# A change to a kernel

A Trainium2 kernel in Tile. Each change is traced through the code before it is run; then its result is given, and at the end why.

## The inputs

From the reference program:

~~~python
kernel_name = 'mk_xattn_ffn_d2_seqx_r4_8e1316'
~~~

The reference program's inputs, by name, type and shape:

~~~text
x: float32 [16, 112, 256]
ctx_1024: float32 [16, 375, 256]
mask_1x1xSxS2_ff0: float32 [1, 1, 112, 375]
mask_BxS_bk1: bool [16, 112]
L0_xattn_wq: float32 [256, 256]
L0_xattn_wk: float32 [256, 256]
L0_xattn_wv: float32 [256, 256]
L0_xattn_wo: float32 [256, 256]
L0_ffn_wr: float32 [8, 256]
L0_ffn_w1: float32 [8, 256, 1024]
L0_ffn_b1: float32 [8, 1024]
L0_ffn_w2: float32 [8, 1024, 256]
L0_ffn_b2: float32 [8, 256]
L1_ffn_gate_w: float32 [256, 8]
L1_ffn_w1: float32 [8, 256, 1024]
L1_ffn_w2: float32 [8, 1024, 256]
L1_ffn_w3: float32 [8, 256, 1024]
~~~

## The kernel

This version passes the check below. Parts that the changes do not touch are left out, as marked.

~~~python
from contextlib import ExitStack
import concourse.bass as bass
import concourse.tile as tile
from concourse import mybir
from concourse.masks import make_identity
from concourse._compat import with_exitstack
F32 = mybir.dt.float32
I32 = mybir.dt.int32
U32 = mybir.dt.uint32
U8 = mybir.dt.uint8
AF = mybir.ActivationFunctionType
ALU = mybir.AluOpType
AX = mybir.AxisListType
PSUM = bass.MemoryType.PSUM
DRAM = bass.MemoryType.DRAM
B, S, S2, D = 16, 112, 375, 256
H, HD = 16, 16
E, F = 8, 1024
KC = D // 128
FC = F // 128
NK, KT = 3, 125
# ... lines 22 to 37 stand in the diff
EPS = 1e-5
# ... lines 39 to 45 stand in the diff
    const = ctx.enter_context(tc.tile_pool(name="const", bufs=1))
    dram = ctx.enter_context(tc.tile_pool(name="dram", bufs=1, space=DRAM))
    wpool = ctx.enter_context(tc.tile_pool(name="wpool", bufs=2))
    small = ctx.enter_context(tc.tile_pool(name="small", bufs=2))
    ident = const.tile([128, 128], F32, name="ident")
    make_identity(nc, ident)
    ones_ = const.tile([S, 128], F32, name="ones_")
    nc.gpsimd.memset(ones_, 1.0)
    ones = ones_[:, :S]
    before = const.tile([S, S], F32, name="before")
    nc.gpsimd.affine_select(
        out=before, in_=ones, pattern=[[1, S]], compare_op=ALU.is_gt, fill=0.0, base=0, channel_multiplier=-1
    )
    iota8 = const.tile([S, E], F32, name="iota8")
    nc.gpsimd.iota(iota8, pattern=[[1, E]], base=0, channel_multiplier=0, allow_small_or_imprecise_dtypes=True)
    zeros = const.tile([128, D], F32, name="zeros")
    nc.gpsimd.memset(zeros, 0.0)
    empty = const.tile([S, NJ, W - D], F32, name="empty")
    nc.gpsimd.memset(empty, 0.0)
# ... lines 65 to 70 stand in the diff
    for i, caps in enumerate((CAPS0, CAPS1)):
        for r, parts in enumerate(caps):
            nc.gpsimd.memset(caps8[:, i, r : r + 1], float(sum(parts)))
    empty1 = const.tile([128, FULL // 128], F32, name="empty1")
    nc.gpsimd.iota(
        empty1, pattern=[[128, FULL // 128]], base=T, channel_multiplier=1, allow_small_or_imprecise_dtypes=True
    )
# ... lines 78 to 84 stand in the diff
    xpool = ctx.enter_context(tc.tile_pool(name="xpool", bufs=1))
    x = xpool.tile([S, B, D], F32, tag="x", name="x")
    dest = const.tile([S, B, TOP_K], I32, name="dest")
    macc = const.tile([S, B + 1, E], F32, name="macc")
    nc.gpsimd.memset(macc[:, 0, :], 0.0)
    bias1 = const.tile([S, B], F32, name="bias1")
    wrT = const.tile([128, KC, E], F32, name="wrT")
    gw = const.tile([128, KC, E], F32, name="gw")
    b1T = const.tile([128, E, FC], F32, name="b1T")
    dest1 = const.tile([S, B, TOP_K], I32, name="dest1")
    macc1 = const.tile([S, B + 1, E], F32, name="macc1")
    nc.gpsimd.memset(macc1[:, 0, :], 0.0)
    ids0, ids1 = (const.tile([128, E], F32, name=f"ids{i}") for i in range(2))
    idn0, idn1 = (const.tile([1, E], I32, name=f"idn{i}") for i in range(2))
    over0, over1 = (const.tile([1, 1], I32, name=f"over{i}") for i in range(2))
    capof0, capof1 = (const.tile([128, E], F32, name=f"capof{i}") for i in range(2))
# ... lines 101 to 106 stand in the diff
        return src[bass.ds(e, 1)].rearrange("o r d -> (o r) d")
    def w_in(src, e, name, pool=wpool, at=None):
        t = pool.tile([128, KC, F], F32, tag="w", name=f"{name}_{e if at is None else at}")
        nc.sync.dma_start(out=t, in_=of_expert(src, e).rearrange("(k p) f -> p k f", p=128))
        return t
    def w_out(src, e, name, pool=wpool, at=None):
        t = pool.tile([128, FC, D], F32, tag="w", name=f"{name}_{e if at is None else at}")
        nc.sync.dma_start(out=t, in_=of_expert(src, e).rearrange("(k p) d -> p k d", p=128))
        return t
    def of_group(n, shape, name, dtype=F32):
        return small.tile([S, 4, *shape], dtype, tag=name, name=name, bufs=3)[:, :n]
# ... lines 118 to 144 left out
    def normed(pool, mv, rstd, j, xt, tag, bufs=2):
# ... lines 146 to 149 left out
        ps = psum.tile([128, KC, S], F32, tag=tag, name="ps_t")
# ... lines 151 to 153 left out
    def chosen(ind, n):
        num = of_group(n, [TOP_K], "num")
        nc.vector.tensor_copy(num, ind[:, :, 0:TOP_K])
        oh = of_group(n, [TOP_K, E], "oh")
        full = [S, n, TOP_K, E]
        nc.vector.tensor_tensor(
            oh,
            iota8.unsqueeze(1).unsqueeze(1).to_broadcast(full),
            num.unsqueeze(3).to_broadcast(full),
            ALU.is_equal,
        )
        return num, oh
    def choices(acc, t0, oh, n):
        m = of_group(n, [E], "m")
        nc.vector.tensor_tensor(m, oh[:, :, 0, :], oh[:, :, 1, :], ALU.add)
# ... lines 169 to 178 stand in the diff
        nc.vector.tensor_reduce(pos, pr, AX.X, ALU.add)
        return pos
    scattered = {"xg": [], "xg1": []}
    def scatter(name, slots, rows, src):
        inst = nc.gpsimd.indirect_dma_start(
            out=slots[:, :], out_offset=bass.IndirectOffsetOnAxis(ap=rows, axis=0), in_=src, in_offset=None
        ).ins
        if scattered[name]:
            tc.declare_no_dep(inst, group=name, reason="other rows")
        tc.add_to_no_dep_group(name, inst)
        scattered[name].append(inst)
    def after_scatters(name, load):
        wait_for(load.ins, scattered[name])
    def wait_for(inst, others):
        for other in others:
# ... lines 194 to 197 left out
    def add_to_tokens(name, e, total, token, y, added):
        inst = nc.gpsimd.indirect_dma_start(
            out=total[:, :], out_offset=bass.IndirectOffsetOnAxis(ap=token, axis=0), in_=y, in_offset=None,
            compute_op=ALU.add,
        ).ins
        group = f"{name}{e}"
        if added[-1]:
            tc.declare_no_dep(inst, group=group, reason="other rows")
        tc.add_to_no_dep_group(group, inst)
        wait_for(inst, added[-2])
        added[-1].append(inst)
    def tiles(rows):
# ... lines 210 to 221 stand in the diff
            more, key.unsqueeze(1).to_broadcast(full), key.unsqueeze(2).to_broadcast(full), ALU.is_gt
        )
        rank = pool.tile([128, E], F32, name="rank", bufs=1)
        nc.vector.tensor_reduce(rank, more, AX.X, ALU.add)
        at = pool.tile(full, F32, name="at", bufs=1)
        nc.vector.tensor_tensor(
            at, rank.unsqueeze(1).to_broadcast(full), order8.unsqueeze(2).to_broadcast(full), ALU.is_equal
        )
        nc.vector.tensor_tensor(more, at, order8.unsqueeze(1).to_broadcast(full), ALU.mult)
        nc.vector.tensor_reduce(ids, more, AX.X, ALU.add)
        nc.vector.tensor_copy(idn, ids[0:1, :])
        nc.vector.tensor_tensor(
            more.rearrange("p r e -> p e r"), at.rearrange("p r e -> p e r"),
            caps.unsqueeze(1).to_broadcast(full), ALU.mult,
        )
        nc.vector.tensor_reduce(capof, more.rearrange("p r e -> p e r"), AX.X, ALU.add)
        nc.vector.tensor_tensor(n, n, capof, ALU.subtract)
        nc.vector.tensor_scalar(n, n, 0.0, None, ALU.max)
        nc.vector.tensor_reduce(over, n[0:1, :], AX.X, ALU.max)
        return at
    cstack = ExitStack()
# ... lines 243 to 249 stand in the diff
    ) as ps_av:
        wq = aw.tile([128, KC, D], F32, name="wq")
        wk = aw.tile([128, KC, D], F32, name="wk")
        wv = aw.tile([128, KC, D], F32, name="wv")
        wo = aw.tile([128, KC, D], F32, name="wo")
        nmask = aw.tile([S, S2], F32, name="nmask")
        mrow = aw.tile([B, S], U8, name="mrow")
        wr_nat = ap.tile([E, D], F32, tag="xn2", name="wr_nat", bufs=6)
        b1_nat = ap.tile([E * FC, 128], F32, tag="xT", name="b1_nat", bufs=1)
        vs = [aw.tile([KT, NK, H, 2 * HD], F32, name=f"v_{i}") for i in range(2)]
# ... lines 260 to 289 left out
        load_x(8, 4)
        for b in range(6, B):
            load_c(b)
            if b == 9:
                load_x(12, 4)
        nc.sync.dma_start(
            out=xg[0:ROWS, :D].rearrange("(r p) d -> p r d", p=128),
            in_=zeros.unsqueeze(1).to_broadcast([128, ROWS // 128, D]),
# ... lines 298 to 312 stand in the diff
        )
        nc.sync.dma_start(
            out=xg1[0:FULL, D:W1].rearrange("(r p) d -> p r d", p=128), in_=empty1.unsqueeze(2)
        )
        for e in range(1, E):
            nc.sync.dma_start(out=xg1[e * FULL : (e + 1) * FULL, :], in_=xg1[0:FULL, :])
        based1 = [
            nc.sync.dma_start(
                out=yd[T : T + FULL, :].rearrange("(r p) d -> p r d", p=128),
                in_=zeros.unsqueeze(1).to_broadcast([128, FULL // 128, D]),
            ).ins
        ]
        nc.sync.dma_start(
# ... lines 326 to 331 stand in the diff
        nc.vector.tensor_copy(band, ident.rearrange("q (i p d) -> q p i d", i=4, p=2))
# ... lines 333 to 339 stand in the diff
        def context_T(b):
            for k in range(KC):
                ps = bank("ps_c")
                for c in range(NK):
                    nc.tensor.transpose(
                        ps[:, c * KT : (c + 1) * KT], c_nat[b][:, c, k * 128 : (k + 1) * 128], ident[:KT, :KT]
                    )
                if k:
                    nc.vector.tensor_copy(c_T[b][:, k, :], ps[:, :S2])
# ... lines 349 to 352 left out
                kTs[b] = ap.tile([128, KC, S2], F32, tag="kT", name="kT")
# ... lines 354 to 359 left out
        def value(b, c0, n):
# ... lines 361 to 370 left out
            nc.vector.tensor_copy(
                vs[b % 2][:, c0 : c0 + n, :, 0:HD],
                ps[:KT, : n * D].rearrange("q (c h d) -> q c h d", c=n, d=HD),
            )
        def layer_norm1(g):
            mv = small.tile([S, QB, 2], F32, tag="mv1", name="mv1")
            for j in range(QB):
                stats(mv, j, x[:, g * QB + j, :])
            xn1[g] = mv, rstd_of(mv, QB, True)
        def normed1(g):
# ... lines 381 to 387 stand in the diff
                    o = (k * QB + j) * S
                    nc.tensor.transpose(ps[:, o : o + S], xn[:, k * 128 : (k + 1) * 128], ident[:S, :S])
            nc.scalar.copy(xnT, ps[:, : KC * QB * S].rearrange("p (k s) -> p k s", k=KC))
            qTs[g] = xnT
        def query_T(g):
            xnT = qTs[g]
            qT = qTs[g] = ap.tile([128, 2, KC, QB * S], F32, tag="qT", name="qT")
            ps = bank("ps_q")
# ... lines 396 to 404 left out
        def queries_first(b):
            raw = raws.pop(b)
# ... lines 407 to 432 left out
        def normed2(b):
            mv, rstd = xn2[b]
            xn2[b] = normed(ap, mv, rstd, 0, x[:, b, :], "xn2", 6)
        def routing_T(b):
            xTs[b] = ap.tile([128, KC, S], F32, tag="xT", name="xT", bufs=1)
            ps = bank("ps_xT")
            for k in range(KC):
                nc.tensor.transpose(ps[:, k * S : (k + 1) * S], xn2[b][:, k * 128 : (k + 1) * 128], ident[:S, :S])
# ... lines 441 to 447 stand in the diff
            ps = bank("ps_l")
            for k in range(KC):
                nc.tensor.matmul(ps[:S, :E], xT[:, k, :], wrT[:, k, :], start=(k == 0), stop=(k == KC - 1))
# ... lines 451 to 500 stand in the diff
            qT, kT = qTs[b // QB], kTs[b]
            q0 = (b % QB) * S
# ... lines 503 to 515 stand in the diff
            )
            ss.append(s)
        def exps(got, i):
            nc.scalar.activation(got[2][i], got[2][i], AF.Exp, bias=got[1][:, i : i + 1], scale=-1.0)
        def turn(k, got, c):
# ... lines 521 to 527 stand in the diff
            else:
                nc.scalar.copy(aT, src)
            turned[k, c] = aT
        def weigh(k, c):
            b, n = divmod(k, NG)
            aT = turned.pop((k, c))
            if b not in avs:
                avs[b] = ps_av.tile([128, NG, S], F32, tag="av", name="av")
            for i in range(4):
# ... lines 537 to 545 left out
                raws[b] = ap.tile([128, NG, S], F32, tag="raw", name="raw", bufs=1)
                nc.scalar.copy(raws[b], avs.pop(b))
        def small_T():
            mrow_f = ap.tile([B, S], F32, tag="raw", name="mrow_f", bufs=1)
# ... lines 550 to 560 left out
        STEPS = NG * B
        beside = {}
        def put(step, place, f, *args):
            beside.setdefault((step, place), []).append((f, args))
        for b in range(B):
            if b:
# ... lines 567 to 571 left out
                if b % QB == 0:
                    put(at - 2, 0, layer_norm1, b // QB)
                    put(at - 1, 0, normed1, b // QB)
                    put(at, 2, query_n, b // QB)
                    put(at + 3, 0, query_T, b // QB)
                put(at + 3, 1, value, b, 0, 2)
            at = NG * b
            put(at + 6, 1, queries_first, b)
            put(at + 7, 2, heads_first, b)
            put(at + 8, 1, output, b)
            put(at + 9, 1, normed2, b)
# ... lines 583 to 589 stand in the diff
            put(at + 1, 2, route_b, g)
# ... lines 591 to 596 stand in the diff
            layer_norm1(0)
            normed1(0)
            context_T(0)
            key_T(0, 0)
            key_T(0, 1)
            query_n(0)
            query_T(0)
            value(0, 0, 2)
            value(0, 2, 1)
            got, was = None, None
            for step in range(max(at for at, _ in beside) + 1):
# ... lines 608 to 631 left out
                    exps(got, 2)
                place(1)
                if now:
                    exps(got, 3)
                if back:
                    weigh(step - 2, 2)
                if was:
                    turn(step - 1, was, 2)
# ... lines 640 to 646 stand in the diff
                nc.vector.tensor_tensor(
                    terms, at[:, r].unsqueeze(2).to_broadcast(full),
                    b1T.rearrange("p e k -> p k e").unsqueeze(1).to_broadcast(full), ALU.mult,
                )
                nc.vector.tensor_reduce(b1s[:, r], terms, AX.X, ALU.add)
    with tc.tile_pool(name="fp", bufs=2) as fp, tc.tile_pool(name="fw", bufs=2) as fw, tc.tile_pool(
        name="ps_ft", bufs=2, space=PSUM
    ) as ps_ft, tc.tile_pool(
        name="ps_fh", bufs=3, space=PSUM
    ) as ps_fh, tc.tile_pool(name="ps_fy", bufs=2, space=PSUM) as ps_fy:
        NT = -(-CAP // ST)
        def slots0(e, r0, rows, own=""):
            xs = fp.tile([ST, -(-rows // ST) if own else NT, W], F32, tag="xs" + own, name="xs", bufs=1 if own else 2)
            src = of_expert(xg[0:ROWS, :].rearrange("(e r) d -> e r d", e=E), e)
            full = rows // ST
            load = nc.sync.dma_start(
                out=xs[:, :full, :], in_=src[r0 : r0 + full * ST, :].rearrange("(j p) d -> p j d", p=ST)
            )
            after_scatters("xg", load)
            if rows > full * ST:
                load = nc.sync.dma_start(out=xs[: rows - full * ST, full, :], in_=src[r0 + full * ST : r0 + rows, :])
                after_scatters("xg", load)
            b2 = fp.tile([ST, D], F32, tag="b2" + own, name="b2", bufs=1 if own else 2)
            of = slice(e, e + 1) if isinstance(e, int) else bass.ds(e, 1)
            nc.sync.dma_start(out=b2, in_=a["L0_ffn_b2"][of, :].to_broadcast([ST, D]))
            return xs, b2
        def turned0(xs, rows, own=""):
            xsT = fp.tile([128, KC, rows if own else CAP], F32, tag="xsT" + own, name="xsT", bufs=1 if own else 2)
            for j, m in tiles(rows):
                ps = ps_ft.tile([128, KC, ST], F32, tag="t", name="ps_t")
                for k in range(KC):
                    nc.tensor.transpose(ps[:, k, :m], xs[:m, j, k * 128 : (k + 1) * 128], ident[:m, :m])
                nc.vector.tensor_copy(xsT[:, :, j * ST : j * ST + m], ps[:, :, :m])
            return xsT
        def parts(rows):
            full = rows // ST
            return [(ST, slice(0, full))] + ([(rows % ST, slice(full, full + 1))] if rows % ST else [])
        def weights_of(xs, rows, number, own=""):
            gate = fp.tile([ST, NT], F32, tag="gate" + own, name="gate", bufs=3)
            token = fp.tile([ST, NT], I32, tag="token" + own, name="token", bufs=3)
            for m, j in parts(rows):
                i = xs[:m, j, :]
                nc.vector.scalar_tensor_tensor(gate[:m, j], i[:, :, D + 2], number(m), i[:, :, D + 1], ALU.is_equal, ALU.mult)
                nc.vector.tensor_tensor(gate[:m, j], gate[:m, j], i[:, :, D], ALU.add)
                nc.vector.tensor_copy(token[:m, j], i[:, :, D + 3])
            return gate, token
        def hidden0(xsT, w1, bias, j0, n):
            made.append(n)
            if len(made) % 2:
                hT = fp.tile([128, FC, 512], F32, tag="hT", name="hT", bufs=1)
            else:
                hT = xpool.tile([128, FC, 512], F32, tag="x", name="hT")
            for f in range(FC):
                ps = ps_fh.tile([128, 512], F32, tag="h", name="ps_h")
                for k in range(KC):
                    nc.tensor.matmul(
                        ps[:, :n],
                        w1[:, k, f * 128 : (f + 1) * 128],
                        xsT[:, k, j0 * ST : j0 * ST + n],
                        start=(k == 0),
                        stop=(k == KC - 1),
                    )
# ... lines 709 to 717 stand in the diff
                for f in range(FC):
                    nc.tensor.matmul(
                        ps[:m], hT[:, f, j * ST : j * ST + m], w2[:, f, :], start=(f == 0), stop=(f == FC - 1)
                    )
                y = fp.tile([ST, D], F32, tag="y", name="y", bufs=4)
                nc.vector.tensor_tensor(y[:m], ps[:m], b2[:m], ALU.add)
                nc.vector.tensor_scalar(y[:m], y[:m], gate[:m, j0 + j : j0 + j + 1], None, ALU.mult)
                rows = token[:m, j0 + j : j0 + j + 1]
                if at is None:
                    add = nc.gpsimd.indirect_dma_start(
                        out=xd[:, :], out_offset=bass.IndirectOffsetOnAxis(ap=rows, axis=0), in_=y[:m], in_offset=None,
                        compute_op=ALU.add,
                    ).ins
# ... lines 731 to 748 stand in the diff
                pending = None
                too_many = nc.values_load(over0[0:1, 0:1], min_val=0, max_val=CAP)
                with tc.If(too_many > 0):
# ... lines 752 to 769 stand in the diff
                n0 += n
        result0(*pending)
    with tc.tile_pool(name="bp", bufs=2) as bp, tc.tile_pool(name="ps_bs", bufs=2, space=PSUM) as ps_bs, tc.tile_pool(
        name="ps_bt", bufs=3, space=PSUM
    ) as ps_bt, tc.tile_pool(name="ps_bo", bufs=2, space=PSUM) as ps_bo, tc.tile_pool(
        name="ps_bl", bufs=1, space=PSUM
    ) as ps_bl:
        x = xpool.tile([S, B, D], F32, tag="x", name="x")
        for t0, n in LOADS:
            load = nc.sync.dma_start(
                out=x[:, t0 : t0 + n, :], in_=xd[t0 * S : (t0 + n) * S, :].rearrange("(b s) d -> s b d", s=S)
            )
            wait_for(load.ins, added[-1])
        mv3s, norm3, xn3, qTs, ss, aTs, pos_ = ({} for _ in range(7))
        mv4s, norm4, xn4, xT4, psl, ms = ({} for _ in range(6))
        group_of = {b: g for g, (t0, n) in enumerate(GROUPS) for b in range(t0, t0 + n)}
# ... lines 786 to 788 left out
        oh = bp.tile([S, B, TOP_K, E], F32, name="oh_all", bufs=1)
        num = bp.tile([S, B, TOP_K], F32, name="num_all", bufs=1)
        def scaled(mv, n, pool, name):
            rstd = rstd_of(mv, n, pool)
            shift = bp.tile([S, n], F32, tag=f"{name}{n}", name=name, bufs=3)
# ... lines 794 to 799 left out
        def rows(at, j, b, tag, bufs):
            rstd, shift = at
# ... lines 802 to 839 left out
        def turn(b):
# ... lines 841 to 844 left out
            aT = bp.tile([KT, NK, S], F32, tag="aT", name="aT", bufs=3)
            nc.scalar.copy(aT, ps[:KT, : NK * S].rearrange("k (c s) -> k c s", c=NK))
            aTs[b] = aT, sm
        def weigh(b):
            aT, sm = aTs.pop(b)
# ... lines 850 to 886 left out
        def route_a(g):
# ... lines 888 to 894 left out
            full = [S, n, TOP_K, E]
# ... lines 896 to 902 left out
        def route_b(g):
            t0, n = GROUPS[g]
            t = slice(t0, t0 + n)
            pos = places(ps_bl, "l", macc1, t0, oh[:, t], ms.pop(g), n)
# ... lines 907 to 910 left out
        def multipliers():
            full = [S, B, TOP_K, E]
# ... lines 913 to 927 left out
            info = bp.tile([S, B, 4], F32, name="info1", bufs=1)
# ... lines 929 to 933 left out
        def put(step, place, f, *args):
            beside.setdefault((step, place), []).append((f, args))
        for b in range(4, B):
            put((0, 0, 1, 1, 2, 2, 3, 3, 4, 5, 6, 7)[b - 4], 1, stats3, b)
        for g, (t0, n) in enumerate(GROUPS):
# ... lines 939 to 979 left out
    with tc.tile_pool(name="gp", bufs=2) as gp, tc.tile_pool(
        name="vpool", bufs=2
    ) as vpool, tc.tile_pool(name="gw", bufs=2) as gwp, tc.tile_pool(name="branch", bufs=3) as branch, tc.tile_pool(name="ps_gh", bufs=2, space=PSUM) as ps_gh, tc.tile_pool(
        name="ps_gy", bufs=2, space=PSUM
    ) as ps_gy, tc.tile_pool(name="ps_gt", bufs=2, space=PSUM) as ps_gt:
        def slots1(e, r0, rows, own=""):
            xs = gp.tile([ST, CAP1 // ST, W1], F32, tag="xs" + own, name="xs")
            src = of_expert(xg1.rearrange("(e r) d -> e r d", e=E), e)
            full = rows // ST
            load = nc.sync.dma_start(
# ... lines 990 to 992 left out
            if rows > full * ST:
                load = nc.sync.dma_start(out=xs[: rows - full * ST, full, :], in_=src[r0 + full * ST : r0 + rows, :])
                after_scatters("xg1", load)
            xT = gp.tile([128, KC, CAP1], F32, tag="xT" + own, name="xT")
            token = gp.tile([ST, CAP1 // ST], I32, tag="token" + own, name="token", bufs=3)
            info = gp.tile([ST, CAP1 // ST, 4], F32, tag="info" + own, name="info")
# ... lines 999 to 1011 left out
        def gates1(at, rows, info, own=""):
            gate = gp.tile([ST, CAP1 // ST], F32, tag="gate" + own, name="gate", bufs=3)
# ... lines 1014 to 1020 left out
            hT = gp.tile([128, FC, 512], F32, tag="hT", name="hT")
# ... lines 1022 to 1038 left out
        def result1(at, hT, w2, token, gate, j0, n):
            if at is not None and j0 == 0:
                added1.append([])
            for j, m in tiles(n):
# ... lines 1043 to 1050 left out
                if at is None:
# ... lines 1052 to 1055 left out
                    wait_for(add, added1[-1])
# ... lines 1057 to 1070 left out
                wait_for(put, copied)
# ... lines 1072 to 1083 left out
        gate = {}
# ... lines 1085 to 1089 left out
        who = [0] + [
            value_on(mybir.EngineType.SP, idn1[0:1, r : r + 1], 1, E - 1) for r in range(1, E)
        ]
        for at in range(E):
# ... lines 1094 to 1107 left out
                            gate_o = gp.tile([ST, CAP1 // ST], F32, tag="gate_o", name="gate")
# ... lines 1109 to 1152 left out
~~~

## The check

Each version is built for the chip and then run in the instruction-level simulator with its race detector on. The run must end, and the outputs must be finite and agree with the reference within bounds. A version can fail by a data race, a semaphore race, a deadlock, NaN or inf, wrong values, a read of memory that it has not written, or a refusal by the build. The simulator fills memory that was never written with NaN and refuses most reads of bytes that still belong to an earlier tile. Tile gives a tile its slot at its first write; tiles of one tag take their slots in the order in which the code first writes them, while other ready work may be reordered; a deadlock over slots is found when the kernel is built.

## Change 1, to the kernel above

~~~diff
--- before.py
+++ after.py
@@ -22,16 +22,19 @@
 T = B * S
 TOP_K = 2
 CAP = max(8, int(max(1, T * TOP_K // E) * 1.25))
-NJ = CAP // S
-ROWS = E * CAP
+EARLY, CAPA, CAPB = 10, 256, 192
+NJ = 8
+SLOTS0 = NJ * S
+ROWS = E * SLOTS0
 FULL = T
 ST = 128
 CAPS1 = ((384, 256), (384, 256), (256, 320), (512,), (512,), (480,), (448,), (384,))
-CAPS0 = ((256, 304), (256, 304), (256, 288), (512,), (480,), (480,), (464,), (416,))
+CAPS0 = ((CAPA, CAPB), (256, 304), (256, 288), (512,), (496,), (480,), (464,), (416,))
 LEAST0 = 384
 CAP1, LEAST1 = max(map(sum, CAPS1)), min(map(sum, CAPS1))
 NG = 4
 GROUPS = ((0, 4), (4, 4), (8, 4), (12, 2), (14, 1), (15, 1))
+GROUPS0 = ((0, 4), (4, 4), (8, 2), (10, 2), (12, 2), (14, 1), (15, 1))
 LOADS = ((0, 1), (1, 3), (4, 4), (8, 4), (12, 4))
 W = D + 4
 W1 = D + 1
@@ -39,7 +42,7 @@
 NEG_BIG = 1.0e9
 BIG = 3.0e38
 JITTER2 = 0.02
-assert CAP == NJ * S and S2 == NK * KT and FULL % ST == 0 and LEAST1 % ST == 0 and CAP1 <= FULL and sum(CAPS0[0]) == CAP
+assert CAP + CAPA <= SLOTS0 and S2 == NK * KT and FULL % ST == 0 and LEAST1 % ST == 0 and CAP1 <= FULL and sum(CAPS0[1]) == CAP
 @with_exitstack
 def xattn_ffn_kernel(ctx: ExitStack, tc: tile.TileContext, a: dict, out: bass.AP):
     nc = tc.nc
@@ -65,6 +68,10 @@
     nc.gpsimd.iota(
         empty[:, :, W - D - 1], pattern=[[S, NJ]], base=T, channel_multiplier=1, allow_small_or_imprecise_dtypes=True
     )
+    behind = const.tile([S, E], F32, name="behind")
+    nc.gpsimd.iota(
+        behind, pattern=[[T - SLOTS0, E]], base=ROWS, channel_multiplier=0, allow_small_or_imprecise_dtypes=True
+    )
     order8 = const.tile([128, E], F32, name="order8")
     nc.gpsimd.iota(order8, pattern=[[1, E]], base=0, channel_multiplier=0, allow_small_or_imprecise_dtypes=True)
     caps8 = const.tile([128, 2, E], F32, name="caps8")
@@ -78,7 +85,7 @@
     numbers = const.tile([S, B], F32, name="numbers")
     nc.gpsimd.iota(numbers, pattern=[[S, B]], base=0, channel_multiplier=1, allow_small_or_imprecise_dtypes=True)
     xg = dram.tile([ROWS + E * T, W], F32, name="xg")
-    xd = dram.tile([T + CAP, D], F32, name="xd")
+    xd = dram.tile([T + SLOTS0, D], F32, name="xd")
     xg1 = dram.tile([E * FULL, W1], F32, name="xg1")
     yd = dram.tile([T + FULL, D], F32, name="yd")
     mt = dram.tile([T + FULL, 4], F32, name="mt")
@@ -101,6 +108,12 @@
     slot = const.tile([128, FULL // ST], F32, name="slot")
     nc.gpsimd.iota(slot, pattern=[[ST, FULL // ST]], base=0, channel_multiplier=1, allow_small_or_imprecise_dtypes=True)
     b1s = const.tile([128, E, FC], F32, name="b1s")
+    pick0 = const.tile([128, E], F32, name="pick0")
+    idf0 = const.tile([128, 1], F32, name="idf0")
+    idfn0 = const.tile([1, 1], I32, name="idfn0")
+    b1f = const.tile([128, FC], F32, name="b1f")
+    limits = [const.tile([S, E], F32, name=f"limits{i}") for i in range(2)]
+    nc.gpsimd.memset(limits[0], float(CAP))
     def of_expert(src, e):
         if isinstance(e, int):
             return src[e]
@@ -169,10 +182,31 @@
         for j in range(n):
             nc.vector.tensor_tensor(acc[:, t0 + j + 1, :], acc[:, t0 + j, :], m[:, j, :], ALU.add)
         return m
-    def places(psum, tag, acc, t0, oh, m, n):
+    def least_chosen(ps, pool, acc, t, pick, number, idn):
+        nc.tensor.matmul(ps, ones_, acc[:, t, :], start=True, stop=True)
+        key = pool.tile([128, E], F32, name="lkey", bufs=1)
+        nc.vector.scalar_tensor_tensor(key, ps, float(E), order8, ALU.mult, ALU.add)
+        low = pool.tile([128, 1], F32, name="low", bufs=1)
+        nc.vector.tensor_reduce(low, key, AX.X, ALU.min)
+        nc.vector.tensor_scalar(pick, key, low, None, ALU.is_equal)
+        nc.vector.tensor_tensor(key, pick, order8, ALU.mult)
+        nc.vector.tensor_reduce(number, key, AX.X, ALU.add)
+        nc.vector.tensor_copy(idn, number[0:1, :])
+        shift = pool.tile([128, E], F32, name="lshift", bufs=1)
+        nc.vector.tensor_scalar(shift, ps, -1.0, float(CAPA), ALU.mult, ALU.add)
+        nc.vector.scalar_tensor_tensor(shift, shift, 0.0, pick, ALU.max, ALU.mult)
+        nc.vector.tensor_tensor(acc[0:1, t, :], acc[0:1, t, :], shift[0:1, :], ALU.add)
+        return shift
+    def places(psum, tag, acc, t0, oh, m, n, limit=None):
         psp = psum.tile([S, n, E], F32, tag=tag, name="ps_p")
         nc.tensor.matmul(psp, before, m, start=True, stop=False)
         nc.tensor.matmul(psp, ones, acc[:, t0 : t0 + n, :], start=False, stop=True)
+        if limit is not None:
+            far = of_group(n, [E], "far")
+            nc.vector.tensor_tensor(far, psp, limit.unsqueeze(1).to_broadcast([S, n, E]), ALU.is_ge)
+            nc.vector.tensor_tensor(far, far, behind.unsqueeze(1).to_broadcast([S, n, E]), ALU.mult)
+            nc.vector.tensor_tensor(far, far, psp, ALU.add)
+            psp = far
         pr = of_group(n, [TOP_K, E], "pr")
         nc.vector.tensor_tensor(pr, oh, psp.unsqueeze(2).to_broadcast([S, n, TOP_K, E]), ALU.mult)
         pos = of_group(n, [TOP_K], "pos")
@@ -210,12 +244,15 @@
         return [(j, min(ST, rows - j * ST)) for j in range(-(-rows // ST))]
     def value_on(engine, ap, least, most):
         return nc.values_load(ap, engines=(engine,), min_val=least, max_val=most)
-    def in_order(pool, counts, most, caps, ids, idn, over, capof):
+    def in_order(pool, counts, most, caps, ids, idn, over, capof, pick=None):
         n = pool.tile([128, E], F32, name="n_", bufs=1)
         nc.vector.tensor_scalar(n, counts, float(most), None, ALU.min)
         key = pool.tile([128, E], F32, name="key", bufs=1)
         nc.vector.scalar_tensor_tensor(key, n, float(E), order8, ALU.mult, ALU.subtract)
-        nc.vector.memset(key[:, 0:1], BIG)
+        if pick is None:
+            nc.vector.memset(key[:, 0:1], BIG)
+        else:
+            nc.vector.scalar_tensor_tensor(key, pick, BIG, key, ALU.mult, ALU.max)
         full = [128, E, E]
         more = pool.tile(full, F32, name="more", bufs=1)
         nc.vector.tensor_tensor(
@@ -243,7 +280,7 @@
     cpool = cstack.enter_context(tc.tile_pool(name="cpool", bufs=1))
     c_nat = [cpool.tile([KT, NK, D], F32, name=f"c_{b}") for b in range(B)]
     c_T = [cpool.tile([128, KC, S2], F32, name=f"cT_{b}") for b in range(B)]
-    with tc.tile_pool(name="aw", bufs=1) as aw, tc.tile_pool(name="ap", bufs=2) as ap, tc.tile_pool(
+    with tc.tile_pool(name="aw", bufs=1) as aw, tc.tile_pool(name="ea", bufs=1) as ea, tc.tile_pool(name="ap", bufs=2) as ap, tc.tile_pool(
         name="ps_sc", bufs=4, space=PSUM
     ) as ps_sc, tc.tile_pool(name="ps_t", bufs=3, space=PSUM) as ps_t, tc.tile_pool(
         name="ps_av", bufs=1, space=PSUM
@@ -298,15 +335,14 @@
         )
         for e in range(E):
             nc.sync.dma_start(
-                out=xg[e * CAP : (e + 1) * CAP, D:W].rearrange("(j p) d -> p j d", p=S), in_=empty
+                out=xg[e * SLOTS0 : (e + 1) * SLOTS0, D:W].rearrange("(j p) d -> p j d", p=S), in_=empty
             )
         based = [
             nc.sync.dma_start(
-                out=xd[T : T + CAP, :].rearrange("(j p) d -> p j d", p=S),
+                out=xd[T : T + SLOTS0, :].rearrange("(j p) d -> p j d", p=S),
                 in_=zeros[:S].unsqueeze(1).to_broadcast([S, NJ, D]),
             ).ins
         ]
-        w1_next, w2_next = w_in(a["L0_ffn_w1"], 0, "w1"), w_out(a["L0_ffn_w2"], 0, "w2")
         nc.sync.dma_start(
             out=xg1[0:FULL, :D].rearrange("(r p) d -> p r d", p=128),
             in_=zeros.unsqueeze(1).to_broadcast([128, FULL // 128, D]),
@@ -326,6 +362,7 @@
             out=mt[T : T + FULL, :].rearrange("(p r) d -> p r d", p=128),
             in_=zeros[:, : FULL // 128 * 4].rearrange("p (r d) -> p r d", d=4),
         )
+        added = [based]
         for v in vs:
             nc.gpsimd.memset(v, 1.0)
         band = ap.tile([128, 2, 4, HD], F32, tag="raw", name="band", bufs=1)
@@ -333,7 +370,7 @@
         nc.vector.tensor_reduce(par, band.rearrange("q p i d -> q p (i d)"), AX.X, ALU.add)
         nc.vector.tensor_scalar(par, par, -1.0 / HD**0.5, None, ALU.mult)
         QB = 2
-        group_of = {b: g for g, (t0, n) in enumerate(GROUPS) for b in range(t0, t0 + n)}
+        group_of = {b: g for g, (t0, n) in enumerate(GROUPS0) for b in range(t0, t0 + n)}
         qTs, kTs, avs, raws, oTs, xTs, xn1, xn2, lgs, tops, routed, rows, turned = ({} for _ in range(13))
         def bank(name):
             return ps_t.tile([128, 512], F32, tag="t", name=name)
@@ -381,7 +418,8 @@
             mv, rstd = xn1[g]
             xn1[g] = [normed(ap, mv, rstd, j, x[:, g * QB + j, :], "xn") for j in range(QB)]
         def query_n(g):
-            xnT = ap.tile([128, KC, QB * S], F32, tag="xnT", name="xnT", bufs=1)
+            xnT = ap.tile([128, CAPA // ST * W], F32, tag="xnT", name="xnT", bufs=1)[:, : KC * QB * S]
+            xnT = xnT.rearrange("p (k s) -> p k s", k=KC)
             ps = bank("ps_x")
             for j, xn in enumerate(xn1.pop(g)):
                 for k in range(KC):
@@ -441,7 +479,7 @@
             nc.scalar.copy(xTs[b], ps[:, : KC * S].rearrange("p (k s) -> p k s", k=KC))
         def logits(b):
             g = group_of[b]
-            t0, n = GROUPS[g]
+            t0, n = GROUPS0[g]
             if b == t0:
                 lgs[g] = of_group(n, [E], "lg")
             xT = xTs.pop(b)
@@ -451,50 +489,115 @@
             nc.vector.tensor_copy(lgs[g][:, b - t0, :], ps[:S, :E])
         def first_two(b):
             g = group_of[b]
-            t0, n = GROUPS[g]
+            t0, n = GROUPS0[g]
             if b == t0:
                 tops[g] = of_group(n, [8], "srt"), of_group(n, [8], "ind", U32)
             srt, ind = tops[g]
             nc.vector.max(srt[:, b - t0, :], lgs[g][:, b - t0, :])
             nc.vector.max_index(ind[:, b - t0, :], srt[:, b - t0, :], lgs[g][:, b - t0, :])
         def route_a(g):
-            t0, n = GROUPS[g]
+            t0, n = GROUPS0[g]
             srt, ind = tops.pop(g)
             num, oh = chosen(ind, n)
             e2 = of_group(n, [], "e2")
             nc.vector.tensor_tensor(e2, srt[:, :, 1], srt[:, :, 0], ALU.subtract)
-            nc.scalar.activation(e2, e2, AF.Exp)
+            nc.scalar.activation(e2, e2, AF.Tanh, scale=0.5)
             routed[g] = num, oh, choices(macc, t0, oh, n), e2
         def gates(g):
-            t0, n = GROUPS[g]
+            t0, n = GROUPS0[g]
             num, oh, m, e2 = routed[g]
             info = of_group(n, [W - D], "info")
-            den = of_group(n, [], "den")
-            nc.vector.tensor_scalar(den, e2, 1.0, None, ALU.add)
-            nc.vector.reciprocal(den, den)
-            nc.vector.tensor_tensor(info[:, :, 0], e2, den, ALU.mult)
-            nc.vector.tensor_tensor(info[:, :, 1], den, info[:, :, 0], ALU.subtract)
+            nc.vector.tensor_scalar(info[:, :, 0], e2, 0.5, 0.5, ALU.mult, ALU.add)
+            nc.vector.tensor_scalar(info[:, :, 1], e2, -1.0, None, ALU.mult)
             nc.vector.tensor_copy(info[:, :, 2], num[:, :, 0])
             nc.vector.tensor_copy(info[:, :, 3], numbers[:, t0 : t0 + n])
             for j in range(n):
                 nc.scalar.copy(xn2[t0 + j][:, D:W], info[:, j, :])
         def route_b(g):
-            t0, n = GROUPS[g]
+            t0, n = GROUPS0[g]
             num, oh, m, _ = routed.pop(g)
-            pos = places(ps_t, "t", macc, t0, oh, m, n)
-            row = of_group(n, [TOP_K], "row")
-            nc.vector.scalar_tensor_tensor(row, num, float(CAP), pos, ALU.mult, ALU.add)
-            over = of_group(n, [TOP_K], "over")
-            nc.vector.tensor_scalar(over, num, float(T - CAP), float(ROWS), ALU.mult, ALU.add)
-            nc.vector.scalar_tensor_tensor(over, pos, float(CAP), over, ALU.is_ge, ALU.mult)
-            rows[g] = row, over
+            rows[g] = num, places(ps_t, "t", macc, t0, oh, m, n, limits[t0 >= EARLY])
         def to_slots(b):
             g = group_of[b]
-            row, over = rows[g]
-            j = b - GROUPS[g][0]
-            nc.vector.tensor_tensor(dest[:, b, :], row[:, j, :], over[:, j, :], ALU.add)
+            num, pos = rows[g]
+            j = b - GROUPS0[g][0]
+            nc.vector.scalar_tensor_tensor(
+                dest[:, b, :], num[:, j, :], float(SLOTS0), pos[:, j, :], ALU.mult, ALU.add
+            )
             for k in range(TOP_K):
                 scatter("xg", xg, dest[:, b, k : k + 1], xn2[b])
+        early = {}
+        def early_choice():
+            shift = least_chosen(bank("ps_n")[:, :E], small, macc, EARLY, pick0, idf0, idfn0)
+            nc.vector.tensor_scalar(limits[1], shift[:S], float(CAP), None, ALU.add)
+            terms = ap.tile([128, FC, E], F32, tag="raw", name="terms", bufs=1)
+            full = [128, FC, E]
+            nc.vector.tensor_tensor(
+                terms, pick0.unsqueeze(1).to_broadcast(full), b1T.rearrange("p e k -> p k e"), ALU.mult
+            )
+            nc.vector.tensor_reduce(b1f, terms, AX.X, ALU.add)
+        def early_loads():
+            e = early["e"] = value_on(mybir.EngineType.SP, idfn0[0:1, 0:1], 0, E - 1)
+            xs = ap.tile([128, CAPA // ST * W], F32, tag="xnT", name="xs", bufs=1).rearrange("p (j d) -> p j d", d=W)
+            early["xs"] = xs
+            load = nc.sync.dma_start(
+                out=xs,
+                in_=of_expert(xg[0:ROWS, :].rearrange("(e r) d -> e r d", e=E), e)[0:CAPA, :].rearrange(
+                    "(j p) d -> p j d", p=ST
+                ),
+            )
+            after_scatters("xg", load)
+            tc.declare_no_dep(load.ins, group="xg", reason="other rows")
+            tc.add_to_no_dep_group("xg", load.ins)
+            early["b2"] = ea.tile([ST, D], F32, name="b2")
+            nc.sync.dma_start(out=early["b2"], in_=a["L0_ffn_b2"][bass.ds(e, 1), :].to_broadcast([ST, D]))
+            early["w"] = w_in(a["L0_ffn_w1"], e, "w1", at=0), w_out(a["L0_ffn_w2"], e, "w2", at=0)
+        def early_T():
+            xsT = early["xsT"] = ap.tile([128, KC, S2], F32, tag="kT", name="xsT")
+            for j in range(CAPA // ST):
+                ps = bank("ps_et")
+                for k in range(KC):
+                    nc.tensor.transpose(
+                        ps[:, k * ST : (k + 1) * ST], early["xs"][:, j, k * 128 : (k + 1) * 128], ident
+                    )
+                nc.scalar.copy(
+                    xsT[:, :, j * ST : (j + 1) * ST], ps[:, : KC * ST].rearrange("p (k s) -> p k s", k=KC)
+                )
+        def early_gates():
+            i = early["xs"]
+            gate = early["gate"] = ea.tile([ST, CAPA // ST], F32, name="gate")
+            token = early["token"] = ea.tile([ST, CAPA // ST], I32, name="token")
+            nc.vector.scalar_tensor_tensor(gate, i[:, :, D + 2], idf0, i[:, :, D + 1], ALU.is_equal, ALU.mult)
+            nc.vector.tensor_tensor(gate, gate, i[:, :, D], ALU.add)
+            nc.vector.tensor_copy(token, i[:, :, D + 3])
+        def early_hidden(f):
+            if f == 0:
+                early["hT"] = []
+            hT = ap.tile([128, S2], F32, tag="s", name="hT", bufs=8)
+            early["hT"].append(hT)
+            ps = ps_sc.tile([128, 512], F32, tag="sc", name="ps_eh")
+            for k in range(KC):
+                nc.tensor.matmul(
+                    ps[:, :CAPA], early["w"][0][:, k, f * 128 : (f + 1) * 128], early["xsT"][:, k, :CAPA],
+                    start=(k == 0), stop=(k == KC - 1),
+                )
+            nc.scalar.activation(hT[:, :CAPA], ps[:, :CAPA], AF.Gelu_apprx_tanh, bias=b1f[:, f : f + 1])
+        def early_result(j, f0, n):
+            if f0 == 0:
+                early["ps"] = ps_sc.tile([128, 512], F32, tag="sc", name="ps_ey")
+                if j == 0:
+                    added.append([])
+            ps = early["ps"][:, :D]
+            for f in range(f0, f0 + n):
+                nc.tensor.matmul(
+                    ps, early["hT"][f][:, j * ST : (j + 1) * ST], early["w"][1][:, f, :],
+                    start=(f == 0), stop=(f == FC - 1),
+                )
+            if f0 + n == FC:
+                y = ap.tile([128, NG * S], F32, tag="aT", name="y", bufs=4)[:, :D]
+                nc.vector.tensor_tensor(y, ps, early["b2"], ALU.add)
+                nc.vector.tensor_scalar(y, y, early["gate"][:, j : j + 1], None, ALU.mult)
+                add_to_tokens("xd", 0, xd, early["token"][:, j : j + 1], y, added)
         def scores(k):
             b, n = divmod(k, NG)
             c, p = n // 2, n % 2
@@ -503,13 +606,13 @@
             ps = []
             for i in range(4):
                 r = slice(32 * i, 32 * i + 32)
-                t = ps_sc.tile([S, S2], F32, tag="sc", name="ps_s")
+                t = ps_sc.tile([128, 512], F32, tag="sc", name="ps_s")[:S, :S2]
                 nc.tensor.matmul(t, qT[r, p, c, q0 : q0 + S], kT[r, c, :], start=True, stop=True)
                 ps.append(t)
             return ps, small.tile([S, 4], F32, tag="nmx", name="nmx"), []
         def least(got, i):
             ps, nmx, ss = got
-            s = ap.tile([S, S2], F32, tag="s", name="s", bufs=8)
+            s = ap.tile([128, S2], F32, tag="s", name="s", bufs=8)[:S]
             nc.vector.tensor_tensor_reduce(
                 out=s, in0=ps[i], in1=nmask, scale=1.0, scalar=BIG, op0=ALU.add, op1=ALU.min,
                 accum_out=nmx[:, i : i + 1],
@@ -521,7 +624,7 @@
             pt = bank("ps_at")
             for i, s in enumerate(got[2]):
                 nc.tensor.transpose(pt[:KT, i * S : (i + 1) * S], s[:, c * KT : (c + 1) * KT], ident[:S, :S])
-            aT = ap.tile([KT, 4, S], F32, tag="aT", name="aT", bufs=4)
+            aT = ap.tile([128, NG * S], F32, tag="aT", name="aT", bufs=4)[:KT].rearrange("k (i s) -> k i s", i=4)
             src = pt[:KT, : 4 * S].rearrange("k (i s) -> k i s", i=4)
             if c == 1:
                 nc.vector.tensor_copy(aT, src)
@@ -583,7 +686,7 @@
             put(at + 10, 0, routing_T, b)
             put(at + 11, 0, logits, b)
             put(at + 11, 1, first_two, b)
-        for g, (t0, n) in enumerate(GROUPS):
+        for g, (t0, n) in enumerate(GROUPS0):
             at = NG * (t0 + n - 1) + 12
             put(at, 1, route_a, g)
             put(at + 1, 0, gates, g)
@@ -591,6 +694,16 @@
             for j in range(n):
                 put(at + 1 + (j if n > 2 else 0), 2, to_slots, t0 + j)
         put(4, 2, small_T)
+        at = NG * (EARLY - 1) + 14
+        put(at, 1, early_choice)
+        put(at + 2, 0, early_loads)
+        put(STEPS, 2, early_T)
+        put(STEPS + 1, 2, early_gates)
+        for f in range(FC):
+            put(STEPS + 2 + f // 2, 2, early_hidden, f)
+        for j in range(CAPA // ST):
+            for i in range(2):
+                put(STEPS + 6 + 2 * j + i, 2, early_result, j, i * FC // 2, FC // 2)
         engines = {mybir.EngineType.PE, mybir.EngineType.Activation, mybir.EngineType.DVE}
         with tc.manual_schedule(engines=engines):
             nc.vector.tensor_scalar(nmask, nmask, -1.0, None, ALU.mult)
@@ -640,7 +753,7 @@
                 place(2)
             ps = bank("ps_n")
             nc.tensor.matmul(ps[:, :E], ones_, macc[:, B, :], start=True, stop=True)
-            at = in_order(small, ps[:, :E], CAP, caps8[:, 0, :], ids0, idn0, over0, capof0)
+            at = in_order(small, ps[:, :E], CAP, caps8[:, 0, :], ids0, idn0, over0, capof0, pick0)
             full = [128, E // 2, FC, E]
             for r in (slice(0, E // 2), slice(E // 2, E)):
                 terms = ap.tile(full, F32, tag="s", name="terms", bufs=8)
@@ -709,9 +822,8 @@
                 nc.scalar.activation(hT[:, f, :n], ps[:, :n], AF.Gelu_apprx_tanh, bias=bias[:, f : f + 1])
             return hT
         made = []
-        added = [based]
         def result0(at, hT, w2, b2, gate, token, j0, n):
-            if at is not None and j0 == 0:
+            if at and j0 == 0:
                 added.append([])
             for j, m in tiles(n):
                 ps = ps_fy.tile([ST, D], F32, tag="y", name="ps_y")
@@ -731,18 +843,19 @@
                     wait_for(add, added[-1])
                 else:
                     add_to_tokens("xd", at, xd, rows, y[:m], added)
-        nxt = slots0(0, 0, CAP)
-        who = [0] + [value_on(mybir.EngineType.SP, idn0[0:1, r : r + 1], 1, E - 1) for r in range(1, E)]
+        nxt, (w1_next, w2_next) = slots0(early["e"], CAPA, CAPB), early["w"]
+        who = [None] + [value_on(mybir.EngineType.SP, idn0[0:1, r : r + 1], 0, E - 1) for r in range(1, E)]
         pending = None
         for at in range(E):
             (xs, b2), w1, w2 = nxt, w1_next, w2_next
-            rows = sum(CAPS0[at])
+            todo = CAPS0[at] if at else (CAPB,)
+            rows = sum(todo)
             if at + 1 < E:
                 nxt = slots0(who[at + 1], 0, sum(CAPS0[at + 1]))
                 pool = wpool if at % 2 else fw
                 w1_next = w_in(a["L0_ffn_w1"], who[at + 1], "w1", pool, at + 1)
                 w2_next = w_out(a["L0_ffn_w2"], who[at + 1], "w2", pool, at + 1)
-            gate, token = weights_of(xs, rows, lambda m: ids0[:m, at : at + 1])
+            gate, token = weights_of(xs, rows, lambda m: ids0[:m, at : at + 1] if at else idf0[:m])
             xsT = turned0(xs, rows)
             if at + 1 == E:
                 result0(*pending)
@@ -752,18 +865,19 @@
                     for o in range(E):
                         v1 = w_in(a["L0_ffn_w1"], o, "w1")
                         v2 = w_out(a["L0_ffn_w2"], o, "w2")
-                        xs_o, b2_o = slots0(o, LEAST0, CAP - LEAST0, "_o")
-                        gate_o, token_o = weights_of(xs_o, CAP - LEAST0, lambda m: float(o), "_o")
-                        for m, j in parts(CAP - LEAST0):
-                            s = slice(LEAST0 // ST + j.start, LEAST0 // ST + j.stop)
+                        for r0 in range(LEAST0, SLOTS0, 2 * ST):
+                            xs_o, b2_o = slots0(o, r0, 2 * ST, "_o")
+                            gate_o, token_o = weights_of(xs_o, 2 * ST, lambda m: float(o), "_o")
+                            j = slice(0, 2)
                             nc.vector.scalar_tensor_tensor(
-                                gate_o[:m, j], slot[:m, s], capof0[:m, o : o + 1], gate_o[:m, j], ALU.is_ge, ALU.mult
+                                gate_o[:, j], slot[:, r0 // ST : r0 // ST + 2], capof0[:, o : o + 1], gate_o[:, j],
+                                ALU.is_ge, ALU.mult,
                             )
-                        hT = hidden0(turned0(xs_o, CAP - LEAST0, "_o"), v1, b1T[:, o, :], 0, CAP - LEAST0)
-                        result0(None, hT, v2, b2_o, gate_o, token_o, 0, CAP - LEAST0)
+                            hT = hidden0(turned0(xs_o, 2 * ST, "_o"), v1, b1T[:, o, :], 0, 2 * ST)
+                            result0(None, hT, v2, b2_o, gate_o, token_o, 0, 2 * ST)
             n0 = 0
-            for n in CAPS0[at]:
-                hT = hidden0(xsT, w1, b1s[:, at, :] if at else b1T[:, 0, :], n0 // ST, n)
+            for n in todo:
+                hT = hidden0(xsT, w1, b1s[:, at, :] if at else b1f, n0 // ST, n)
                 if pending is not None:
                     result0(*pending)
                 pending = (at, hT, w2, b2, gate, token, n0 // ST, n)
~~~

### Trace

1. The diff in order.
 - Constants: NJ 5→8, SLOTS0=896, ROWS=7168, CAPS0[0]=(256,192), GROUPS0 with a cut at 10.
 - Tiles: `behind`, larger `empty` and `xd`; `pick0`, `idf0`, `idfn0`, `b1f`, `limits`.
 - Routing: `least_chosen` shifts `macc[:,10,:]`; `places` takes a limit; `in_order` takes a pick.
 - Pool `ea`; tag "xnT" widened to 520 floats; expert 0's weight prefetch removed; `added` moved up.
 - Gates by Tanh; `to_slots` with stride SLOTS0.
 - `early_*` functions on tags "raw", "xnT", "kT", "s", "aT", PSUM tags "t" and "sc", and their `put` calls.
 - FFN loop: step 0 handles slots 256..447; the overflow branch uses chunks of 256.

2. Constants. T=1792, CAP=560. 560+256=816 ≤ 896 and 256+304=560, so the assert holds. 7168/128=56 divides. The padding tokens run T..T+895 and `xd` has T+896 rows. An overflow row is 896e+pos+7168+896e = 7168+1792e+pos, inside ROWS+E*T=21504. This closes.

3. Does the shift reach the right rows? Group (8,2) has at=4*9+12=48: `route_a` at (48,1), `route_b` and `to_slots` at step 49. `early_choice` is at (50,1). Group (10,2) starts at 56. `choices` of (8,2) writes macc index 10, `least_chosen` adds the shift on partition 0 at 50, and 56 builds index 11 from it. The (8,2) `places` reads indices 8..9 only. Later rows of the picked expert start at 256 or above, and its limit is 560+shift ≤ 816. The capacity rule keeps its meaning.

4. `in_order`: `pick*BIG` against `key` by max gives rank 0 to the picked expert. The other keys 8n-order stay positive and distinct for n ≥ 1. Ties at 0 need two experts with no tokens; at a mean of 448 that is remote. Overflow: min(count,560)-448 is positive exactly when slots past 448 are filled. The chunks 384..639 and 640..895 with `slot >= capof0` cover 816. `slot[:, 5:7]` is inside 14 columns.

5. Gates: with d=second minus first, exp(d)/(1+exp(d)) = 0.5+0.5*tanh(d/2), and (1-exp(d))/(1+exp(d)) = -tanh(d/2). Both lines match the removed ones.

6. DRAM ordering. At step 52 `scattered["xg"]` holds b=0..9, and `after_scatters` makes the load wait for all 20. Later scatters have no dependency on it, yet the picked expert's rows then start at 256 and the load reads 0..255. Rows it does not fill were set by the zero and `empty` DMAs. The `xd` adds of slots 0..255 and 256..447 share group "xd0" and touch distinct tokens; `if at and j0 == 0` keeps the second call in the early list. `added[-2]` is `based` for both. The lines that fill `based` further are left out.

7. Engine operands. `far` reads at most one PSUM tensor per instruction. `least_chosen` does likewise. The matmul outputs are 8, 256 and 256 columns, each in one bank, and the PSUM pools stay at 4+3+1 banks. The Trainium skill's PSUM page allows one PSUM tensor input per VectorE instruction, so these are legal.

8. Space. Growth: `ea` 1088 bytes, "xnT" 288, constants near 260, `small` near 190, about 1.8 KiB in all. The visible tiles of this phase come near 209 to 210 thousand bytes of about 212,800. Several tiles sit in omitted lines, so the total cannot be formed. It stays an open risk.

9. Tags "raw", "s", "kT", "aT". In (50,1) the list has `queries_first(11)` first (4*11+6=50), which pops raw 11; `terms` follows, and raw 12 comes at step 53. "kT": `xsT` is written at (64,2), after the last scores at 63. "s": eight `hT` tiles at 66..69 on eight slots, with the last score tiles turned at 64; the final `terms` come after step 73. "aT" has no other user by 71. These close.

10. Tag "xnT", `bufs=1`. `xs` is first written by `early_loads` at step 4*9+14+2=52, place 0. Its last reads are `early_T` at (64,2) and `early_gates` at (65,2). The slot is held from 52 to 65. Does any `query_n` come between? The calls are `put(at, 2, query_n, b // QB)` and `put(at + 3, 0, query_T, b // QB)`, for b=14 the last. The definition of that `at` is left out.

11. The printed lines bound it. `query_T(7)` must precede `scores(56)`, which belongs to b=14, so at+3 ≤ 55 unless place 0 of step 56 still precedes the scores. `value(b, 0, 2)` at (at+3, 1) overwrites chunks 0 and 1 of `vs[b % 2]`, whose last readers are the `weigh` calls of k=4b-5 at step 4b-3, before place 1; so at+3 ≥ 4b-3=53. Hence at is 50, 51 or 52 (or 53). For b=1 the low choices are -2 and -1, steps the loop never runs, while 4b-4 gives 0. The value 52 fits best, though it is not printed.

12. With at=52: (52,0) writes `xs`, then (52,2) `query_n(7)` needs the only "xnT" slot. Its first write is the ACT copy into `xnT`. The slot is freed after PE and DVE reads at 64 and 65. PE, ACT and DVE run in code order under `manual_schedule`. `scores(56)` needs `qT` of group 7, which needs `query_T(7)`, which needs that copy. PE cannot reach step 64 before step 56. The wait is a cycle over a slot, found at build. With at=53 the cycle is the same.

13. With at=51: `query_n(7)` at (51,2) takes the slot first, `xs` waits on SP until `query_T(7)` at step 54, and nothing on PE, ACT or DVE before step 64 needs it. Then no cycle exists.

14. The remaining FFN code. `slots0(early["e"], 256, 192)` loads 128+64 rows, `parts(192)` and `tiles(192)` match, and the two early weights free their "w" slots after result 0, before expert 2's are needed. In the branch `made` grows by 16, so the parity is kept. This closes.

15. Ranking: the "xnT" slot held from 52 to 65 across the last `query_n` is the first fault, certain on every schedule if the omitted `at` is 4(b-1), which the bounds favour. Space comes next, unresolved. Routing, gates and DRAM ordering hold. The forecast is a build-time deadlock over the "xnT" slot, with real doubt left by the unprinted line.

Verdict before the run: it deadlocks (chance of passing: 42 in 100).

### Result

The version deadlocked.

~~~text
DeadlockException: Deadlock detected!
Tile xnT_4738 (needed by I-4744, InstTensorCopy from kernel.py::428) is waiting for a slot of tag 'xnT' (without tag= or offset=, a tile's tag is its name) of pool 'ap' (bufs=1); all of that tag's slots are held by xs_4670.
Tile ps_at_4784 (needed by I-4785, InstMatmult from kernel.py::626) is waiting for a slot of tag 't' of pool 'ps_t' (bufs=3); all of that tag's slots are held by ps_at_4758, ps_k_4767, ps_x_4739.
If the tiles on a line above must be live at the same time, raise bufs= for their tag or give some of them another tag.
  line 1263, in kernel: with tile.TileContext(nc) as tc:
~~~

## Trying a fix

Step 12 found it: xs_4670 from `early_loads` holds the only "xnT" slot, so xnT_4738 of the last `query_n`, written by I-4744, waits. The second line's ps_x_4739 is that source bank, stuck behind it. With this tag kept, the load must come after `query_n(7)`, yet before step 57 scatters more rows.

~~~diff
--- before.py
+++ after.py
@@ -697,5 +697,5 @@
         at = NG * (EARLY - 1) + 14
         put(at, 1, early_choice)
-        put(at + 2, 0, early_loads)
+        put(at + 6, 0, early_loads)
         put(STEPS, 2, early_T)
         put(STEPS + 1, 2, early_gates)
~~~

`early_loads` now runs at step 56, place 0. The bounds of step 11 put `query_T(7)` earlier, or earlier in that same list, so the slot frees before `xs` takes it. The next scatters come at step 57, so the load still waits for the same 20, and `early_T` comes only at 64. The tile sizes stay as they were, so the open space total of step 8 and some left-out lines are the main risk. Chance of passing: 77 in 100.

The patched version failed with a data race.

~~~text
RaceCondition: Single-core race (core 0)
READ(xg_107) without proper synchronization with prior op WRITE(xg_107) that updates DMASW4_49 to 32, but this READ only waited on DMASW4_49 >= 16. Both are SDMA packets (numbered per (queue, engine) ring, over the whole run, in the order their producers registered them): prior is packet #12 on SWDGE queue 0 (qPoolDynamic) engine 9; current is packets on HWDGE queue of SP (qSPDynamicHW) engines 0,1,2,3,4,5,6,7,8,9,10,11,12,13,14,15 (#64 on engine 0): different DMA queues, and nothing but a waited semaphore orders packets across queues. Remedy: wait the earlier DMA's semaphore before issuing th [cut]
[cut]
~~~

### A second try, on top of the first

The build now ends: the slot fault is gone, and a race it hid shows. The message, cut twice, has an SP READ of xg_107 that waited for DMASW4_49 >= 16, while the earlier Pool WRITE, packet #12, raises it to 32. Likely this is the load in `early_loads`. `after_scatters` asks for 20 waits, then the change's `tc.declare_no_dep(load.ins, group="xg", ...)` frees the load from exactly that group. If packets count scatters from 0, #12 is token block 6. By step 56 `normed2(11)` has reused an "xn2" slot (six) of block 5, so scatters 0 to 11 are waited for indirectly and 12 is the first that is not. The load reads rows they wrote and must keep its waits. Only later scatters need freedom from the load: group membership plus their own declaration gives that.

~~~diff
--- before.py
+++ after.py
@@ -548,5 +548,4 @@
             )
             after_scatters("xg", load)
-            tc.declare_no_dep(load.ins, group="xg", reason="other rows")
             tc.add_to_no_dep_group("xg", load.ins)
             early["b2"] = ea.tile([ST, D], F32, name="b2")
~~~

The first scatter joins its group without a declaration too, so this form is already in use. The load keeps its 20 waits, and scatters from step 57 on still declare themselves free of it; by step 3 their rows lie outside 0..255. No cycle forms, since the 20 scatters that the load waits for need nothing from it. The risks are a group rule that still drops the waits, a report on the later scatters against this READ, and untested values after step 56. Chance of passing: 73 in 100.

The patched version passed the check.

The run confirms that both hunks together pass; the patched version was not run on a chip. It cures both faults and places the load, with the bias and weight loads beside it, four steps later in the code. The first cause's "yet before step 57 scatters more rows" is false: a later place would only wait for more scatters. The first forecast's "the load still waits for the same 20" was refuted. That the READ is this load was inferred.

## Why change 1 failed

A tile waits at its first write until a slot of its tag is free, and engines under `manual_schedule` keep code order. The first rule is given with the check and shows in the message. The second is inferred from the name `manual_schedule`, and the deadlock agrees with it. Before the change `query_n` was the one printed user of the `bufs=1` tag, so each tile was followed only by its own kind, already read.

The second fault has its own rule: `tc.declare_no_dep` on an instruction lifts its direct dependencies on the members already in the group, here also the waits that `after_scatters` had just asked for. This is borne out by the runs, since the body of `wait_for` is left out. As the message says, nothing but a waited semaphore orders packets across DMA queues. Before the change the loads of `xg` never declared themselves free of the group, so their waits stood.

On a chip. The build stops while the instructions are being ordered, so no program exists and nothing reaches a chip.

The trace in hindsight. The forecast of a deadlock was right. Steps 10 to 12 decided it. The message stops TensorE earlier than the trace's route, at a transpose wanting a `ps_t` slot rather than at `scores(56)`, but the cycle over `"xnT"` is the same. Steps 10 and 11 rested on the left-out `at` of the `b` loop. The result excludes 51, the no-cycle case of step 13, and 50 with it.

Step 6 took the call of `after_scatters` for a wait on all 20 scatters and did not weigh the declaration in the next line. Step 15's statement that DRAM ordering holds is false for the same reason. The deadlock hid that race until the first try. The space doubt of step 8 is settled for the patched version, which has the same tiles and builds. The filling of `based`, left out in step 6, stays unprinted.

To carry over. When a long-lived tile borrows a `bufs=1` tag inside a hand-ordered schedule, list every later first write of that tag. Check that the borrower's last read does not depend, by engine order, by data or by a wait for a slot, on one that comes after the borrower's own first write. Where a load joins a no-dependency group, check which side declares: later writers of rows that it does not read may be freed from the load, but the load must keep its waits on the writers whose rows it reads.
